# Reordered start-up of the fused attention and expert layer: PE warm-up matmuls, earlier expert-bias work, split W2 load, later Pool constants, per-half first rope product

A Trainium2 kernel in raw Bass, reviewed for correctness before it was run.

## The reference

~~~python
import numpy as np
import jax
import jax.numpy as jnp
def _softmax(x, axis=-1):
    return jax.nn.softmax(x, axis=axis)
def _gelu(x):
    return jax.nn.gelu(x, approximate=True)
def _silu(x):
    return jax.nn.silu(x)
def _sigmoid(x):
    return jax.nn.sigmoid(x)
def _layernorm(x, axis=-1, eps=1e-05):
    m = jnp.mean(x, axis=axis, keepdims=True)
    v = jnp.var(x, axis=axis, keepdims=True)
    return (x - m) / jnp.sqrt(v + eps)
def _scatter_add(tgt, idx, src, axis=0):
    return tgt.at[idx].add(src)
def _segment_sum(src, seg, n):
    return jax.ops.segment_sum(src, seg, n)
kernel_name = 'mk_seq_preln_d1_jaxref_r8_f1b352'
def setup_inputs(seed: int=0):
    np.random.seed(seed)
    _w = jnp.asarray
    def _L0_attn_setup():
        import jax, jax.numpy as jnp
        import numpy as np
        import math
        S = 128
        EPS = 1e-05
        def _rope_seq(x):
            B, L, two, s = x.shape
            half = s // 2
            pos = jnp.arange(L, dtype=jnp.float32)[:, None]
            inv_freq = 10000.0 ** (jnp.arange(half, dtype=jnp.float32) / half)
            sinusoid = pos[..., None] * inv_freq[None, None, :]
            sin = jnp.sin(sinusoid)
            cos = jnp.cos(sinusoid)
            x1, x2 = jnp.split(x, 2, axis=-1)
            return jnp.concatenate([x1 * cos - x2 * sin, x2 * cos + x1 * sin], axis=-1)
        key = jax.random.key(seed)
        ks = jax.random.split(key, 8)
        B, L, D = (8, 128, 128)
        E = 2 * D
        x = jax.random.normal(ks[0], (B, L, D), dtype=jnp.float32)
        g = jnp.ones((1,), dtype=jnp.float32)
        uv_w = jax.random.normal(ks[1], (2 * E + S, D), dtype=jnp.float32) * 0.02
        gamma = jax.random.uniform(ks[2], (2, S), dtype=jnp.float32)
        beta = jax.random.uniform(ks[3], (2, S), dtype=jnp.float32)
        w_rel = jax.random.uniform(ks[4], (2 * L - 1,), dtype=jnp.float32)
        o_w = jax.random.normal(ks[5], (D, E), dtype=jnp.float32) * 0.02
        res_scale = jnp.ones((D,), dtype=jnp.float32)
        return {'x': x, 'g': g, 'uv_w': uv_w, 'gamma': gamma, 'beta': beta, 'w_rel': w_rel, 'o_w': o_w, 'res_scale': res_scale}
    _L0_attn_in = _L0_attn_setup()
    def _L0_ffn_setup():
        import jax, jax.numpy as jnp
        import numpy as np
        B, S, H, F, E, K = (4, 512, 128, 512, 8, 2)
        LN_EPS = 1e-05
        key = jax.random.key(seed)
        kx, kr, k1, k2 = jax.random.split(key, 4)
        x = jax.random.normal(kx, (B, S, H), dtype=jnp.float32)
        gamma = jnp.ones((H,), jnp.float32)
        beta = jnp.zeros((H,), jnp.float32)
        Wr = jax.random.normal(kr, (H, E), jnp.float32) * 0.02
        br = jnp.zeros((E,), jnp.float32)
        W1 = jax.random.normal(k1, (E, H, F), jnp.float32) * (1.0 / np.sqrt(H))
        b1 = jnp.zeros((E, F), jnp.float32)
        W2 = jax.random.normal(k2, (E, F, H), jnp.float32) * (1.0 / np.sqrt(F))
        b2 = jnp.zeros((E, H), jnp.float32)
        return {'x': x, 'gamma': gamma, 'beta': beta, 'Wr': Wr, 'br': br, 'W1': W1, 'b1': b1, 'W2': W2, 'b2': b2}
    _L0_ffn_in = _L0_ffn_setup()
    _d = {'L0_attn_x': _L0_attn_in['x'], 'L0_attn_g': _L0_attn_in['g'], 'L0_attn_uv_w': _L0_attn_in['uv_w'], 'L0_attn_gamma': _L0_attn_in['gamma'], 'L0_attn_beta': _L0_attn_in['beta'], 'L0_attn_w_rel': _L0_attn_in['w_rel'], 'L0_attn_o_w': _L0_attn_in['o_w'], 'L0_attn_res_scale': _L0_attn_in['res_scale'], 'L0_ffn_gamma': _L0_ffn_in['gamma'], 'L0_ffn_beta': _L0_ffn_in['beta'], 'L0_ffn_Wr': _L0_ffn_in['Wr'], 'L0_ffn_br': _L0_ffn_in['br'], 'L0_ffn_W1': _L0_ffn_in['W1'], 'L0_ffn_b1': _L0_ffn_in['b1'], 'L0_ffn_W2': _L0_ffn_in['W2'], 'L0_ffn_b2': _L0_ffn_in['b2']}
    _x0 = _d['L0_attn_x']
    _d['L0_attn_x'] = jax.random.normal(jax.random.fold_in(jax.random.key(seed), 1), (8, 512, 128), dtype=_x0.dtype)
    del _x0
    return _d
def reference(L0_attn_x, L0_attn_g, L0_attn_uv_w, L0_attn_gamma, L0_attn_beta, L0_attn_w_rel, L0_attn_o_w, L0_attn_res_scale, L0_ffn_gamma, L0_ffn_beta, L0_ffn_Wr, L0_ffn_br, L0_ffn_W1, L0_ffn_b1, L0_ffn_W2, L0_ffn_b2):
    def _L0_attn_ref(x, g, uv_w, gamma, beta, w_rel, o_w, res_scale):
        import jax, jax.numpy as jnp
        import numpy as np
        import math
        S = 128
        EPS = 1e-05
        def _rope_seq(x):
            B, L, two, s = x.shape
            half = s // 2
            pos = jnp.arange(L, dtype=jnp.float32)[:, None]
            inv_freq = 10000.0 ** (jnp.arange(half, dtype=jnp.float32) / half)
            sinusoid = pos[..., None] * inv_freq[None, None, :]
            sin = jnp.sin(sinusoid)
            cos = jnp.cos(sinusoid)
            x1, x2 = jnp.split(x, 2, axis=-1)
            return jnp.concatenate([x1 * cos - x2 * sin, x2 * cos + x1 * sin], axis=-1)
        B, L, D = x.shape
        E = (uv_w.shape[0] - S) // 2
        sqrt_s = math.sqrt(S)
        norm = jnp.linalg.norm(x, axis=-1, keepdims=True) * D ** (-0.5)
        xn = x / jnp.maximum(norm, EPS) * g
        uv = jax.nn.silu(xn @ uv_w.T)
        u = uv[..., :E]
        v = uv[..., E:2 * E]
        base = uv[..., 2 * E:]
        base = base[:, :, None, :] * gamma[None, None] + beta
        base = _rope_seq(base)
        q = base[:, :, 0]
        k = base[:, :, 1]
        qk = jnp.einsum('bis,bjs->bij', q, k)
        idx = jnp.arange(L)[None, :] - jnp.arange(L)[:, None] + (L - 1)
        qk = qk + w_rel[idx][None]
        kernel = jnp.square(jax.nn.relu(qk / sqrt_s))
        out = u * jnp.einsum('bij,bje->bie', kernel, v)
        out = out @ o_w.T
        return x * res_scale + out
    def _L0_ffn_ref(x, gamma, beta, Wr, br, W1, b1, W2, b2):
        import jax, jax.numpy as jnp
        import numpy as np
        B, S, H, F, E, K = (4, 512, 128, 512, 8, 2)
        LN_EPS = 1e-05
        residual = x
        mu = jnp.mean(x, axis=-1, keepdims=True)
        var = jnp.var(x, axis=-1, keepdims=True)
        xn = (x - mu) * jax.lax.rsqrt(var + LN_EPS) * gamma + beta
        probs = jax.nn.softmax(xn @ Wr + br, axis=-1)
        scores, idx = jax.lax.top_k(probs, K)
        def expert_fn(w):
            W1_e, b1_e, W2_e, b2_e = w
            return jax.nn.relu(xn @ W1_e + b1_e) @ W2_e + b2_e
        full = jax.lax.map(expert_fn, (W1, b1, W2, b2))
        full = jnp.moveaxis(full, 0, 2)
        c = jnp.einsum('ef,efh->eh', jax.nn.relu(b1), W2) + b2
        c_total = c.sum(axis=0)
        sel_full = jnp.take_along_axis(full, idx[..., None], axis=2)
        c_sel = c[idx]
        output = jnp.sum(scores[..., None] * (sel_full - c_sel + c_total), axis=2)
        return residual + output
    x = L0_attn_x
    x = x + _L0_attn_ref(_layernorm(x, axis=-1), L0_attn_g, L0_attn_uv_w, L0_attn_gamma, L0_attn_beta, L0_attn_w_rel, L0_attn_o_w, L0_attn_res_scale)
    x = x + _L0_ffn_ref(_layernorm(x, axis=-1), L0_ffn_gamma, L0_ffn_beta, L0_ffn_Wr, L0_ffn_br, L0_ffn_W1, L0_ffn_b1, L0_ffn_W2, L0_ffn_b2)
    return x
_drawn_inputs = setup_inputs
def setup_inputs(seed=0):
    import zlib
    import numpy as np
    out = dict(_drawn_inputs(seed))
    spreads = {'L0_attn_res_scale': (1.0, 0.2),
     'L0_ffn_gamma': (1.0, 0.2),
     'L0_ffn_beta': (0.0, 0.1),
     'L0_ffn_br': (0.0, 0.1),
     'L0_ffn_b1': (0.0, 0.1),
     'L0_ffn_b2': (0.0, 0.1)}
    factors = {}
    for name, (base, spread) in spreads.items():
        noise = np.random.default_rng([zlib.crc32(name.encode()), seed]).standard_normal(out[name].shape)
        drawn = base * np.exp(spread * noise) if base else spread * noise
        out[name] = jnp.asarray(drawn.astype(out[name].dtype))
    for name, factor in factors.items():
        out[name] = (out[name] * factor).astype(out[name].dtype)
    return out
~~~

## The kernel before

This version passed the check below.

Parts that the change does not touch are left out, as marked.

~~~python
import concourse.bass as bass
from concourse import mybir
from contextlib import ExitStack
BATCH, L, D, S, E = 8, 512, 128, 128, 256
NE, F, TOPK = 8, 512, 2
P = 128
T = L // P
NT = BATCH * T
ROWS = BATCH * L
REGION = ROWS + P
SLOTS = NE * REGION + P
NSLOT = 16
FIRST, OLD = 5, 6
NA = FIRST * L * TOPK // P - (NE - 1)
NB1 = (OLD * L * TOPK - NA * P + NE * (P - 1)) // P
NB2 = ((OLD + 1) * L * TOPK - NA * P + NE * (P - 1)) // P
LV = 3
NBLK = ROWS * TOPK // P + NE - 1
NB = NBLK - NA
RW = D + 2
NOWHERE = ROWS * TOPK + 808
EPS = 1e-5
POOL_A, POOL0, ROPE, SOFT, TOP, POS = 9, 22, 4, 10, 3, 6
SEG_AT = 8
TABA, TAIL_AT, TABB = 16, 2, 22
HALF = S // 2
PARTS = ((0, 0), (0, 1), (1, 0))
MID_AT, XN_AT, ROUTER_AT, EXP_AT, PREFIX_AT, COUNT_AT = 2, 3, 5, 7, 8, 10
SCATTER_AT, TAILS_AT, ADD_AT, RES_AT = 11, 29, 61, 4
WROW = F + D + T
def build_layer(nc, x, g, uv_w, gamma, beta, w_rel, o_w, res_scale, ffn_gamma, ffn_beta,
                Wr, br, W1, b1, W2, b2, rope_cos, rope_sin, out):
    f32, f32r, u32, i32 = mybir.dt.float32, mybir.dt.float32r, mybir.dt.uint32, mybir.dt.int32
    ALU = mybir.AluOpType
    ACT = mybir.ActivationFunctionType
    AX = mybir.AxisListType.X
    slots = nc.dram_tensor("slots", [SLOTS, RW], f32).ap()
    y2 = nc.dram_tensor("y2", [ROWS * TOPK, D], f32).ap()
    w_long = nc.dram_tensor("w_long", [1, 3 * P], f32).ap()
    NREL = w_rel.shape[1]
    ctx = ExitStack()
    with ctx:
        def sb(name, shape, dt=f32):
            return ctx.enter_context(nc.sbuf_tensor(name, shape, dt))
        def sem(name):
            return ctx.enter_context(nc.semaphore(name))
        def ps(name, shape):
            return ctx.enter_context(nc.psum_tensor(name, shape, f32))
        B_xT, B_m = ps("B_xT", [P, 512]), ps("B_m", [P, 512])
        B_uv, B_S, B_o = ps("B_uv", [P, 1024]), ps("B_S", [P, 2, 512]), ps("B_o", [P, 1024])
        B_T = (B_xT[:, 0:P], B_S[:, 0, 0:P])
        B_h = (B_uv[:, 0:F], B_uv[:, F:2 * F])
        B_y = (B_o[:, 0:D], B_o[:, 512:512 + D])
        ident = sb("ident", [P, P])
        flip = sb("flip", [P, P])
        ones = sb("ones", [P, P])
        before = sb("before", [P, P])
        minus_half = sb("minus_half", [P, 2 * T])
# ... lines 59 to 70 left out
        G = sb("G", [P, 2, 2 * P], f32r)
# ... lines 72 to 74 left out
        g_col = sb("g_col", [P, 1])
        cosT = sb("cosT", [P, L])
        sinT = sb("sinT", [P, L])
        res_rep = sb("res_rep", [P, D])
# ... lines 79 to 82 left out
        W1s = sb("W1s", [P, NE, WROW])
        W2s = sb("W2s", [P, NE * F])
        b1_rows = sb("b1_rows", [NE * T, P])
        b1_min = sb("b1_min", [P, NE * T])
# ... lines 87 to 117 left out
        K = sb("K", [P, T, L])
# ... lines 119 to 164 left out
        blk_s = sb("blk_s", [P, max(NA, NB)])
        blk_r = sb("blk_r", [P, max(NA, NB)])
        row_tab = sb("row_tab", [P, NBLK], i32)
        w_tab = sb("w_tab", [P, NBLK], i32)
        d_tab = sb("d_tab", [P, NBLK], i32)
        xb = sb("xb", [P, NSLOT, RW])
        xbT = sb("xbT", [P, 2, P])
        hT = K[:, 0:2, :]
        W1c = [b[:, :, :].rearrange("p k l -> p (k l)")[:, 0:WROW] for b in (t1, t2, qk, s_rel)]
        yd = sb("yd", [P, 2, D])
        yb = u2[:, :, :].rearrange("p q l -> p (q l)").rearrange("p (n d) -> p n d", n=NSLOT)
        fin = [x_all[:, b * T * TOPK:(b + 1) * T * TOPK, :].rearrange("p (t k) d -> p t k d", k=TOPK) for b in range(4)]
        fin += [w.rearrange("p k l -> p (k l)").rearrange("p (t k d) -> p t k d", t=T, k=TOPK)
                for w in (gbase[:, :, :], th_v[:, :].rearrange("p (k l) -> p k l", k=2))]
        fin += [v2[:, q, :, :].rearrange("p t (k d) -> p t k d", k=TOPK) for q in range(2)]
        s_dve0, s_act0 = sem("setup_dve_step"), sem("table_loaded")
        s_ld_uvw, s_ld_b1, s_ld_small, s_ld_skew = sem("uvw_loaded"), sem("b1_loaded"), sem("small_loaded"), sem("skew_loaded")
        s_w_row, s_ld_rope, s_ld_rep, s_ld_w1 = sem("bias_row_filled"), sem("rope_loaded"), sem("rep_loaded"), sem("w1_loaded")
        s_ld_w2, s_ld_b2 = sem("w2_loaded"), sem("b2_loaded")
        s_ld_g, s_ld_affine, s_ld_last = sem("g_loaded"), sem("ffn_affine_loaded"), sem("last_bias_loaded")
        s_pool0 = sem("pool_constants")
        s_wT_ps, s_wT = sem("weights_transposed_psum"), sem("weights_transposed")
        s_b1_ps, s_b1 = sem("b1T_ps"), sem("b1T_step")
        s_c_ps, s_c_rows, s_d_ps, s_d = sem("c_rows_ps"), sem("c_rows_ready"), sem("d_ps"), sem("d_ready")
        x_loaded = sem("x_loaded")
        ln1_step, ln1_var, ln1_rstd = sem("ln1_step"), sem("ln1_var"), sem("ln1_rstd")
        mr1_ready, rg_ready, xs_ready, z_ready, res_step = sem("mr1_ready"), sem("rg_ready"), sem("xs_ready"), sem("z_ready"), sem("res_step")
        xT_ps, xT_ready, xT_split = sem("xT_ps"), sem("xT_ready"), sem("xT_split")
        proj_ps, silu_done = sem("proj_ps"), sem("silu_done")
        scaled, rope_step = sem("base_scaled"), sem("rope_step")
        s_ps, k_step = sem("scores_ps"), sem("k_step")
        av_ps, gated, ow_ps, x1_ready = sem("av_ps"), sem("gated"), sem("ow_ps"), sem("x1_ready")
        ln2_step, ln2_var, ln2_rstd = sem("ln2_step"), sem("ln2_var"), sem("ln2_rstd")
        sc2_ready, xs2_ready, acc_ready = sem("sc2_ready"), sem("xs2_ready"), sem("acc_ready")
        xn_copied = (sem("xn_copied_even"), sem("xn_copied_odd"))
        xnT_ps, xnT_ready, logit_ps = sem("xnT_ps"), sem("xnT_ready"), sem("logit_ps")
        soft_step, exp_done = sem("softmax_step"), sem("exp_done")
# ... lines 202 to 222 left out
        def tok(b):
            return bass.ds(b * T, T)
        def apart(eng):
            eng.sem_inc(takes_wait[eng.engine], 1)
        def pipeline(eng):
            def at(t):
                return [b if 0 <= b < BATCH else None for b in (t + 2, t + 1, t, t - 1)] + [t]
            for t in range(1, BATCH):
                yield at(t)
        def loads_of(n):
            return 16 * (n // NSLOT + 1)
        def puts_below(k, end):
            return 16 * len(range(k, end, NSLOT))
        def y2_rows(b):
            return y2[b * L * TOPK:(b + 1) * L * TOPK, :].rearrange("(t p k) d -> p t (k d)", p=P, k=TOPK)
        def out_rows(b):
            return out[b, :, :].rearrange("(t p) d -> p t d", p=P)
        def zero_tails(eng, experts):
            for e in experts:
                row = eng.value_load(tail_pos[0:1, e:e + 1], min_val=0, max_val=SLOTS - 2 * P)
                eng.dma_start(slots[bass.ds(row, P), :], zrow[:, :]).then_inc(tails, 16)
        @block.sync
        def _(sp):
            def load_x(b):
                if b > 0:
                    sp.wait_ge(x_loaded, 16 * b)
                sp.dma_start(x_all[:, b * T:(b + 1) * T, :],
                             x[b, :, :].rearrange("(t p) d -> p t d", p=P)).then_inc(x_loaded, 16)
            load_x(0)
            sp.dma_start(uvw_raw[:, :, :], uv_w.rearrange("(c p) d -> p c d", p=P)).then_inc(s_ld_uvw, 16)
            with nc.allow_non_contiguous_dma(reason="128 words each, once"):
                sp.dma_start(g_col[:, :], g.partition_broadcast(P)).then_inc(s_ld_g, 16)
                sp.dma_start(b1_rows[:, :], b1.rearrange("e (c p) -> (e c) p", p=P)).then_inc(s_ld_b1, 16)
                load_x(1)
                sp.dma_start(cosT[:, :], rope_cos).then_inc(s_ld_rope, 16)
                for lo, hi in ((0, HALF), (HALF, 0)):
                    sp.dma_start(sinT[lo:lo + HALF, :], rope_sin[hi:hi + HALF, :]).then_inc(s_ld_rope, 16)
                sp.dma_start(W2s[:, :].rearrange("p (e c d) -> p e c d", e=NE, c=T),
                             W2.rearrange("e (c p) d -> p e c d", p=P)).then_inc(s_ld_w2, 16)
                for rep, vector in ((res_rep, res_scale), (br_rep, br)):
                    sp.dma_start(rep[:, :], vector.partition_broadcast(P)).then_inc(s_ld_rep, 16)
                load_x(2)
                sp.dma_start(wr_sb[:, :], Wr).then_inc(s_ld_affine, 16)
                sp.dma_start(fg_col[:, :], ffn_gamma.rearrange("(d a) -> d a", a=1)).then_inc(s_ld_affine, 16)
                sp.dma_start(fb_col[:, :], ffn_beta.rearrange("(d a) -> d a", a=1)).then_inc(s_ld_affine, 16)
            sp.dma_start(c_rows[NE + 1:2 * NE + 1, :], b2).then_inc(s_ld_b2, 16)
            sp.dma_start(W1s[:, :, 0:F],
                         W1.rearrange("e h f -> h e f")).then_inc(s_ld_w1, 16)
            for b in range(3, BATCH):
                load_x(b)
            sp.wait_ge(s_pool0, POOL0)
            sp.dma_start(slots[NE * REGION:SLOTS, :], zrow[:, :]).then_inc(dump_zeroed, 16)
            def copy_rows(b):
                sp.wait_ge(xs2_ready, b + 1)
                after(sp, scattered[b % 2], 16 * TOPK * T * (b // 2))
                sp.dma_start(rows[:, b % 2, 1, :, 0:D], rows[:, b % 2, 0, :, 0:D]).then_inc(xn_copied[b % 2], 16)
            for b in range(BATCH - 1):
# ... lines 280 to 332 left out
        def _(pool):
            pool.memset(ones[:, :], 1.0).then_inc(s_pool0, 1)
            pool.memset(ident[:, :], 0.0).then_inc(s_pool0, 1)
            pool.memset(eye8[:, :, :], 0.0).then_inc(s_pool0, 1)
            pool.memset(flip[:, :], 0.0).then_inc(s_pool0, 1)
            pool.memset(minus_half[:, :], -0.5).then_inc(s_pool0, 1)
            pool.wait_ge(s_pool0, 5)
            pool.affine_select(out=ident[:, :], in_=ident[:, :], compare_op=ALU.not_equal, fill=1.0,
                               base=0, pattern=[[-1, P]], channel_multiplier=1).then_inc(s_pool0, 1)
            pool.affine_select(out=before[:, :], in_=ones[:, :], compare_op=ALU.is_gt, fill=0.0,
                               base=0, pattern=[[1, P]], channel_multiplier=-1).then_inc(s_pool0, 1)
            pool.affine_select(out=eye8[:, :, :], in_=eye8[:, :, :], compare_op=ALU.not_equal, fill=1.0,
# ... lines 345 to 347 left out
            def later_constants():
# ... lines 349 to 351 left out
                pool.memset(taken[:, 0:1], 0.0).then_inc(s_pool0, 1)
                pool.iota(iota8[:, :], [[1, NE]], 0, 0, allow_small_or_imprecise_dtypes=True).then_inc(s_pool0, 1)
                pool.iota(region8[:, :], [[REGION, NE]], 0, 0, allow_small_or_imprecise_dtypes=True).then_inc(s_pool0, 1)
                pool.iota(blk_id[:, :], [[1, NBLK]], 0, 0, allow_small_or_imprecise_dtypes=True).then_inc(s_pool0, 1)
                pool.iota(blk128[:, :], [[P, NBLK]], 0, 0, allow_small_or_imprecise_dtypes=True).then_inc(s_pool0, 1)
                pool.iota(dest[:, :, :], [[1, TOPK], [TOPK * P, T]], 0, TOPK,
                          allow_small_or_imprecise_dtypes=True).then_inc(s_pool0, 1)
                pool.wait_ge(s_pool0, POOL_A + 9)
                pool.affine_select(out=upto[:, :, :], in_=upto[:, :, :], compare_op=ALU.is_ge, fill=0.0,
# ... lines 361 to 367 left out
                pool.wait_ge(s_pool0, POOL0)
            def ln1_pow(b):
                pool.wait_ge(ln1_var, b + 1)
                after(pool, z_ready, b)
# ... lines 372 to 380 left out
                pool.tensor_tensor(res[:, :, :], z[:, q % 2], x_all[:, tok(b), :], ALU.add).then_inc(res_step, 1)
            def ln2_pow(b):
                pool.wait_ge(ln2_var, b + 1)
                pool.tensor_tensor(rs2[:, :, :], pw2[:, :, :],
                                   minus_half[:, :].rearrange("p (a t) -> p a t", a=2),
                                   ALU.pow).then_inc(ln2_rstd, 1)
            def scatter_tile(b, q, c):
                if c == 0:
                    pool.wait_ge(pos_step, POS * (b + 1))
                    pool.wait_ge(soft_step, SOFT * (b + 1))
                    pool.wait_ge(xn_copied[b % 2], 16 * (b // 2 + 1))
                pool.indirect_dma_start(
                    out=slots, out_offset=bass.IndirectOffsetOnAxis(ap=pos[:, q % 2, c:c + 1], axis=0),
                    in_=rows[:, q % 2, c // T, c % T, :], in_offset=None).then_inc(scattered[b % 2], 16)
            def scatter(b, q):
                for c in range(TOPK * T):
                    scatter_tile(b, q, c)
            ln1_pow(0)
            later_constants()
            ln1_pow(1)
            pool.wait_ge(s_ld_rep, 16 * 2)
            ln1_pow(2)
            residual(0, 0)
            for n, p, a, r, q in pipeline(pool):
                if a is not None and n is not None:
                    residual(a, q)
                if r is not None:
                    ln2_pow(r)
                if n is not None:
                    ln1_pow(n)
                if r is not None and r > 0 and n is not None:
                    scatter(r - 1, q)
                if a == BATCH - 2:
                    residual(a, q)
                    scatter(r - 1, q)
                if a == BATCH - 1:
                    scatter(r - 1, q)
            ln2_pow(BATCH - 1)
# ... lines 419 to 431 left out
        def _(act):
            act.dma_start(w_row[:, 0:NREL], w_rel).then_inc(s_ld_skew, 16)
            act.dma_start(ow_raw[:, :], o_w).then_inc(s_ld_uvw, 16)
            act.wait_ge(s_pool0, 1)
            nc.scalar.activation(xnT[:, 0:1], ones[:, 0:1], ACT.Silu).then_inc(s_act0, 1)
            act.wait_ge(s_w_row, 1)
            act.dma_start(w_long, w_row[:, :]).then_inc(s_ld_skew, 16)
# ... lines 439 to 442 left out
            act.wait_ge(s_ld_skew, 32)
            act.dma_start(w_skew[:, :], bass.AP(tensor=w_long.tensor, offset=0,
                                                ap=[[1, P], [1, 2 * P]])).then_inc(s_ld_skew, 16)
            def evac_xT(b, q):
# ... lines 447 to 449 left out
            def silu(b, n, q):
                act.wait_ge(proj_ps, 3 * b + n + 1)
                if n == 0:
                    after(act, scaled, 2 * b)
                if n == 1:
                    after(act, gated, b - 1)
# ... lines 456 to 488 left out
            def squares(b, j):
                act.wait_ge(s_ps, 4 * b + j + 1)
                after(act, k_step, 8 * b + 2 * j - 2)
                after(act, s_ld_last, 0 if b else 16)
                nc.scalar.activation(s_rel[:, j % 2, :], B_S[:, j % 2, :], ACT.Relu, bias=w_last[:, :]).then_inc(k_step, 1)
                if j == 0:
                    after(act, av_ps, b)
                act.wait_ge(k_step, 8 * b + 2 * j + 1)
                nc.scalar.activation(K[:, j, :], s_rel[:, j % 2, :], ACT.Square).then_inc(k_step, 1)
            def scale_base(b):
# ... lines 499 to 501 left out
                for k in range(2):
                    nc.scalar.activation(gbase[:, k, :], base2[:, :], ACT.Identity, bias=gb[:, 1, k:k + 1],
                                         scale=gb[:, 0, k:k + 1]).then_inc(scaled, 1)
            def residual_of_ffn(i):
                act.wait_ge(sc2_ready, i // T + 1)
# ... lines 507 to 585 left out
                if n + 2 < NBLK:
                    block_input(n + 2)
                if n == XN_AT:
                    evac_xnT(BATCH - 1)
                if n % 2 == 0 and RES_AT <= n < RES_AT + 2 * NT:
                    residual_of_ffn((n - RES_AT) // 2)
                if n == EXP_AT:
                    exps(BATCH - 1)
            for k in range(NSLOT):
                act.wait_ge(blk_stored[k], puts_below(k, NBLK))
            for t in (1, 3):
                act.dma_start(fin[BATCH - 1][:, t].rearrange("p k d -> p (k d)"),
                              y2_rows(BATCH - 1)[:, t, :]).then_inc(late_loaded[t], 16)
            for t in (1, 3):
                act.wait_ge(late_step, 2 * t + 2)
                act.dma_start(out_rows(BATCH - 1)[:, t, :], acc[:, (BATCH - 1) * T + t, :]).then_inc(stored, 16)
        @block.tensor
        def _(te):
            te.wait_ge(s_pool0, POOL_A)
            te.wait_ge(s_ld_uvw, 32)
            for c in range(4):
                last = nc.tensor.transpose(B_uv[:, c * P:(c + 1) * P], uvw_raw[:, c, :], ident[:, :])
            nc.tensor.transpose(B_uv[:, 4 * P:5 * P], uvw_raw[:, 4, :], ident[:, :])
            for c in range(2):
                last = nc.tensor.transpose(B_uv[:, 640 + c * P:768 + c * P], ow_raw[:, c * P:(c + 1) * P], ident[:, :])
            last.then_inc(s_wT_ps, 1)
            te.wait_ge(s_ld_b1, 16)
            nc.tensor.transpose(B_m[:, 0:NE * T], b1_rows[:, :], ident[0:NE * T, 0:NE * T]).then_inc(s_b1_ps, 1)
            def bias_window():
                te.wait_ge(s_ld_skew, 48)
                for s in range(2):
                    d = 1 - s
                    last = nc.tensor.matmul(B_o[:, s * P:(s + 1) * P], w_skew[:, d * P:(d + 1) * P], flip[:, :],
                                            start=True, stop=True)
                last.then_inc(s_wT_ps, 1)
            def constant_rows(experts):
                if 0 in experts:
                    te.wait_ge(s_b1, 4)
                    te.wait_ge(s_ld_w2, 16)
                for e in experts:
                    for c in range(T):
                        i = e * T + c
                        last = nc.tensor.matmul(B_m[0:NE + 1, P:2 * P], b1_cols[:, i, :], W2s[:, i * D:(i + 1) * D],
                                                start=(i == 0), stop=(i == NE * T - 1))
                if NE - 1 in experts:
                    last.then_inc(s_c_ps, 1)
            def constants_of(h):
                if h == 0:
                    te.wait_ge(s_c_rows, 1)
                    te.wait_ge(s_pool0, POOL0)
                    te.wait_ge(s_ld_b2, 16)
                after(te, s_d, h)
                for i in range(4):
                    last = nc.tensor.matmul(B_m[:, i * D:(i + 1) * D], own[:, 4 * h + i, :], c_rows[:, :],
                                            start=True, stop=True)
                last.then_inc(s_d_ps, 1)
            def transpose_x(b):
                after(te, silu_done, 3 * b - 2)
                for t in range(T):
                    te.wait_ge(xs_ready, T * b + t + 1)
                    last = nc.tensor.transpose(B_xT[:, t * P:(t + 1) * P], xs[:, t, :], ident[:, :])
                last.then_inc(xT_ps, 1)
            def project_base(b, q):
                te.wait_ge(xT_split, b + 1)
                for k, (w_part, x_part) in enumerate(PARTS):
                    last = nc.tensor.matmul(B_xT[:, :], uvT[:, w_part, 4 * P:5 * P], xT[:, q % 2, x_part, :],
                                            start=(k == 0), stop=(k == len(PARTS) - 1))
                last.then_inc(proj_ps, 1)
            def project_u(b, q):
                after(te, silu_done, 3 * b)
                for c in range(2):
                    for k, (w_part, x_part) in enumerate(PARTS):
                        last = nc.tensor.matmul(B_uv[:, c * 512:(c + 1) * 512], uvT[:, w_part, c * P:(c + 1) * P],
                                                xT[:, q % 2, x_part, :], start=(k == 0), stop=(k == len(PARTS) - 1))
                last.then_inc(proj_ps, 1)
            def project_v(b, q):
                te.wait_ge(silu_done, 3 * b + 2)
                for t in range(T):
                    for k, (x_part, w_part) in enumerate(PARTS):
                        last = nc.tensor.matmul(B_uv[:, t * E:(t + 1) * E], xT[:, q % 2, x_part, t * P:(t + 1) * P],
                                                uvT[:, w_part, E:2 * E], start=(k == 0), stop=(k == len(PARTS) - 1))
                last.then_inc(proj_ps, 1)
            def scores(b):
                te.wait_ge(rope_step, ROPE * (b + 1))
                for j in range(T):
                    if not isinstance(b, int) or 4 * b + j >= 2:
                        te.wait_ge(k_step, 8 * b + 2 * j - 3)
                    varies = (2 - j) * P
                    last = nc.tensor.matmul(B_S[:, j % 2, :], qk[:, 1, j * P:(j + 1) * P], qk[:, 0, :],
                                            start=True, stop=True)
                    if varies > 0:
                        for part in range(2):
                            last = nc.tensor.matmul(B_S[:, j % 2, L - varies:], ident_r[:, :], G[:, part, 0:varies],
                                                    start=False, stop=(part == 1), skip_group_check=True)
                    last.then_inc(s_ps, 1)
            def attend(b, q, tiles):
# ... lines 682 to 691 left out
            def output(b):
                te.wait_ge(gated, b + 1)
                for t in range(T):
                    for c in range(2):
                        last = nc.tensor.matmul(B_o[:, t * P:(t + 1) * P], go[:, c, t * P:(t + 1) * P], owT[:, c, :],
                                                start=(c == 0), stop=(c == 1))
                last.then_inc(ow_ps, 1)
            def transpose_xn(b, q):
# ... lines 700 to 703 left out
                for t in range(T):
                    last = nc.tensor.transpose(B_m[:, t * P:(t + 1) * P], rows[:, q % 2, 0, t, 0:D], ident[:, :])
                last.then_inc(xnT_ps, 1)
            def router(b):
                te.wait_ge(xnT_ready, b + 1)
                for t in range(T):
                    last = nc.tensor.matmul(B_m[:, t * NE:(t + 1) * NE], xnT[:, t * P:(t + 1) * P], wr_sb[:, :],
                                            start=True, stop=True)
                last.then_inc(logit_ps, 1)
            def prefix(b):
                te.wait_ge(top_step, TOP * (b + 1))
                nc.tensor.matmul(B_m[:, 0:T * NE], before_r[:, :], sel[:, :, :], start=True, stop=False)
                for t in range(T - 1):
                    nc.tensor.matmul(B_m[:, (t + 1) * NE:T * NE], ones_r[:, :],
                                     sel[:, t, :].unsqueeze(1).broadcast_to([P, T - 1 - t, NE]),
                                     start=False, stop=False, skip_group_check=True)
                last = nc.tensor.matmul(B_m[:, 0:T * NE], ones_r[:, :], selcum[:, :].unsqueeze(1).broadcast_to([P, T, NE]),
                                        start=False, stop=True)
                last.then_inc(prefix_ps, 1)
            def count(i, batches):
                te.wait_ge(pos_step, POS * batches)
                nc.tensor.matmul(B_m[:, 0:NE], ones_r[:, :], selcum[:, :], start=True, stop=True).then_inc(cnt_ps, 1)
            def block_rows(n):
                te.wait_ge(blk_loaded[n % NSLOT], loads_of(n))
# ... lines 728 to 730 left out
                if n == 1:
                    te.wait_ge(k_step, 8 * BATCH - 3)
                nc.tensor.transpose(B_T[n % 2], xb[:, n % NSLOT, 0:D], ident[:, :]).then_inc(xbT_ps, 1)
            def hidden(n):
                te.wait_ge(W1c_ready, n + 1)
                te.wait_ge(xbT_ready, n + 1)
                after(te, h_ready, n - 1)
                for c in range(T):
                    last = nc.tensor.matmul(B_h[n % 2][:, c * P:(c + 1) * P], W1c[n % 4][:, c * P:(c + 1) * P],
                                            xbT[:, n % 2, :], start=True, stop=True)
                last.then_inc(h_ps, 1)
            def expert_out(n):
                w = te.value_load(w_tab[0:1, n:n + 1], min_val=0, max_val=(NE - 1) * F)
                te.wait_ge(h_ready, n + 1)
                after(te, yd_ready, n - 1)
                if n == 0:
                    te.wait_ge(x1_ready, BATCH)
                for c in range(T):
                    last = nc.tensor.matmul(B_y[n % 2], hT[:, n % 2, c * P:(c + 1) * P],
                                            W2s[:, bass.ds(w + c * D, D)], start=(c == 0), stop=(c == T - 1))
                last.then_inc(y_ps, 1)
            transpose_x(0)
            bias_window()
            te.wait_ge(s_wT, 2)
            project_base(0, 0)
            project_u(0, 0)
            constant_rows((0, 1))
            project_v(0, 0)
            constant_rows((2,))
            te.wait_ge(s_wT, 4)
            scores(0)
            transpose_x(1)
            constant_rows((3, 4))
            project_base(1, 1)
            project_u(1, 1)
            constant_rows((5, 6, 7))
            attend(0, 0, (0, 1))
            constants_of(0)
            transpose_x(2)
            attend(0, 0, (2,))
            constants_of(1)
            attend(0, 0, (3,))
            project_v(1, 1)
            project_base(2, 2)
            output(0)
            for n, p, a, r, q in pipeline(te):
                if a == BATCH - 2:
# ... lines 778 to 827 left out
        def _(dve):
            def chain(s, total, b):
                count = [0]
                def link(ins, wait=True):
                    count[0] += 1
                    assert count[0] <= total
# ... lines 834 to 839 left out
            def scan_constants():
                dve.wait_ge(s_pool0, POOL_A)
                cp(ones_r[:, :], ones[:, :])
                cp(before_r[:, :], before[:, :])
                ts(selcum[:, :], ones[:, 0:NE], 0.0, None, ALU.mult).then_inc(s_dve0, 1)
            def bias_row():
                dve.wait_ge(s_ld_skew, 16)
                cp(w_row[:, NREL:], w_row[:, NREL - 1:NREL].broadcast_to([1, 3 * P - NREL])).then_inc(s_w_row, 1)
            def weights_high():
                dve.wait_ge(s_wT_ps, 1)
                cp(uvT[:, 0, :], B_uv[:, 0:640]).then_inc(s_wT, 1)
            def weights_low():
                dve.wait_ge(s_wT, 1)
                tt(uvT[:, 1, :], B_uv[:, 0:640], uvT[:, 0, :].bitcast(f32), ALU.subtract)
                cp(owT[:, :, :], B_uv[:, 640:896].rearrange("p (c d) -> p c d", c=2)).then_inc(s_wT, 1)
            def expert_bias():
                dve.wait_ge(s_b1_ps, 1)
                ts(d_b1[:, :, D:D + T], B_m[:, 0:NE * T].rearrange("p (e c) -> p e c", e=NE), -1.0, None,
                   ALU.mult).then_inc(s_b1, 1)
                ts(b1_min[:, :], B_m[:, 0:NE * T], 0.0, None, ALU.min).then_inc(s_b1, 1)
                ts(b1_cols[:, :, NE:NE + 1].rearrange("p i m -> p (i m)"), B_m[:, 0:NE * T], 0.0, None,
                   ALU.max).then_inc(s_b1, 1)
                dve.wait_ge(s_b1, 2)
# ... lines 863 to 866 left out
            def bias_window():
                dve.wait_ge(s_wT_ps, 2)
                cp(ident_r[:, :], ident[:, :])
                dve.wait_ge(s_ld_last, 16)
                ts(G[:, 0, :], B_o[:, 0:2 * P], w_last[:, :], None, ALU.subtract).then_inc(s_wT, 1)
# ... lines 872 to 882 left out
                    last = nc.vector.bn_aggr(mv1[:, t, :], st1[:, t, :])
                link(last)
                ts(pw1[:, 0, :], mv1[:, :, 1], EPS, None, ALU.add)
                link(ts(c1[:, :], mv1[:, :, 1], EPS * EPS, EPS ** 3, ALU.mult, ALU.add))
                tt(pw1[:, 1, :], mv1[:, :, 1], c1[:, :], ALU.max).then_inc(ln1_var, 1)
            def ln1_apply(b):
                dve.wait_ge(ln1_rstd, b + 1)
                after(dve, z_ready, b)
                stt(mr1[:, :], mv1[:, :, 0], -1.0, rs1[:, 0, :], ALU.mult, ALU.mult).then_inc(mr1_ready, 1)
                after(dve, xs_ready, T * b)
                ts(rg[:, :], rs1[:, 1, :], g_col[:, :], None, ALU.mult).then_inc(rg_ready, 1)
                dve.wait_ge(rg_ready, 2 * b + 1)
                stt(mrg[:, :], mv1[:, :, 0], -1.0, rg[:, :], ALU.mult, ALU.mult).then_inc(rg_ready, 1)
            def xT_rest(b, q):
                dve.wait_ge(xT_ready, b + 1)
                tt(xT[:, q % 2, 1, :], B_xT[:, :], xT[:, q % 2, 0, :].bitcast(f32), ALU.subtract).then_inc(xT_split, 1)
            both = [P, 2, L]
            def rope_cos(b):
                dve.wait_ge(s_ld_rope, 48)
                dve.wait_ge(scaled, 2 * b + 2)
                after(dve, rope_step, ROPE * b)
                tt(t1[:, :, :], gbase[:, :, :], cosT[:, :].unsqueeze(1).broadcast_to(both),
                   ALU.mult).then_inc(rope_step, 1)
            def rope_sin(b):
                after(dve, rope_step, ROPE * b)
                dve.wait_ge(scaled, 2 * b + 2)
                for lo, hi in ((0, HALF), (HALF, 0)):
                    tt(t2[lo:lo + HALF, :, :], gbase[hi:hi + HALF, :, :],
                       sinT[hi:hi + HALF, :].unsqueeze(1).broadcast_to([HALF, 2, L]), ALU.mult).then_inc(rope_step, 1)
            def rope_sum(b):
                dve.wait_ge(rope_step, ROPE * b + 3)
                after(dve, s_ps, 4 * b)
                tt(qk[:, :, :], t1[:, :, :], t2[:, :, :], ALU.add).then_inc(rope_step, 1)
            def gate(b, q):
                dve.wait_ge(av_ps, b + 1)
                after(dve, ow_ps, b)
                tt(go[:, :, :], B_o[:, :].rearrange("p (c l) -> p c l", c=2),
# ... lines 920 to 946 left out
            def logits(b):
                link = chain(soft_step, SOFT, b)
                dve.wait_ge(logit_ps, b + 1)
                link(tt(lg[:, :, 0:NE], B_m[:, 0:T * NE].rearrange("p (t e) -> p t e", t=T),
                        br_rep[:, :].unsqueeze(1).broadcast_to([P, T, NE]), ALU.add))
                for t in range(T):
# ... lines 953 to 958 left out
                link(last)
                return link
            def softmax(b, q, link):
                dve.wait_ge(exp_done, b + 1)
# ... lines 963 to 1051 left out
            def table_b():
                count = [0]
                def tab(ins):
                    count[0] += 1
                    ins.then_inc(tabB_step, 1)
                    dve.wait_ge(tabB_step, count[0])
                    return count[0]
                pns = [P, NB, LV * NE]
                dve.wait_ge(cnt_ps, 4)
                tab(cp(cnt[:, :], B_m[:, 0:NE]))
                assert tab(tt(tail_pos[:, :], cnt[:, :], region8[:, :], ALU.add)) == TAIL_AT
                tab(ts(cnt_i[:, 0, :], cnt[:, :], float(P - 1), None, ALU.add))
# ... lines 1064 to 1095 left out
                tt(hT[:, n % 2, :].rearrange("p (c r) -> p c r", c=T), B_h[n % 2].rearrange("p (c r) -> p c r", c=T),
                   W1c[n % 4][:, F + D:F + D + T].unsqueeze(2).broadcast_to([P, T, P]), ALU.max).then_inc(h_ready, 1)
            def expert_sum(n):
                dve.wait_ge(y_ps, n + 1)
                after(dve, y_ready, n - 1)
                tt(yd[:, n % 2, :], B_y[n % 2], W1c[n % 4][:, F:F + D], ALU.add).then_inc(yd_ready, 1)
            def add_choice(i):
                b, k = i // TOPK, i % TOPK
                a = acc[:, b * T:(b + 1) * T, :]
                if k == 0:
                    dve.wait_ge(acc_ready, T * (b + 1))
                    dve.wait_ge(fin_loaded[b], 16)
                else:
                    dve.wait_ge(fin_step, i)
                tt(a, a, fin[b][:, :, k, :], ALU.add).then_inc(fin_step, 1)
            bias_row()
            ln1_stats(0)
            scan_constants()
            weights_high()
            dve.wait_ge(s_ld_g, 16)
            ln1_apply(0)
            weights_low()
            expert_bias()
            xT_rest(0, 0)
            bias_window()
            ln1_stats(1)
            rope_cos(0)
            rope_sin(0)
            ln1_apply(1)
            rope_sum(0)
            ln1_stats(2)
            xT_rest(1, 1)
            ln1_apply(2)
            rope_cos(1)
            dve.wait_ge(s_c_ps, 1)
            cp(c_rows[0:NE + 1, :], B_m[0:NE + 1, P:2 * P]).then_inc(s_c_rows, 1)
            rope_sin(1)
            rope_sum(1)
            xT_rest(2, 2)
            gate(0, 0)
            ln2_stats(0)
# ... lines 1137 to 1208 left out
_INS = ["L0_attn_x", "L0_attn_g", "L0_attn_uv_w", "L0_attn_gamma", "L0_attn_beta", "L0_attn_w_rel",
# ... lines 1210 to 1217 left out
def kernel(**inputs):
# ... lines 1219 to 1225 left out
    args = [nc.dram_tensor(name, a.shape, mybir.dt.from_np(a.dtype), kind="ExternalInput").ap()
            for name, a in arrays.items()]
    out = nc.dram_tensor("out", (BATCH, L, D), mybir.dt.float32, kind="ExternalOutput").ap()
# ... lines 1229 to 1232 left out
~~~

## The change

The change shortens the start of the kernel. Twelve dummy fp32 matmuls raise the PE clock while the first loads are in flight. The small `b1` transpose and its Vector work move ahead of the weight transposes, and W2 arrives in two pieces so the expert constant rows can begin early. Pool computes `ln1_pow(1)` first and leaves the constants needed later until the first rope is finished. The first `rope_cos` starts on each half of `gbase` as soon as ScalarE has produced it.

~~~diff
--- before.py
+++ after.py
@@ -21,8 +21,9 @@
 NOWHERE = ROWS * TOPK + 808
 EPS = 1e-5
 POOL_A, POOL0, ROPE, SOFT, TOP, POS = 9, 22, 4, 10, 3, 6
 SEG_AT = 8
+WARM = 12
 TABA, TAIL_AT, TABB = 16, 2, 22
 HALF = S // 2
 PARTS = ((0, 0), (0, 1), (1, 0))
 MID_AT, XN_AT, ROUTER_AT, EXP_AT, PREFIX_AT, COUNT_AT = 2, 3, 5, 7, 8, 10
@@ -179,9 +180,9 @@
         fin += [v2[:, q, :, :].rearrange("p t (k d) -> p t k d", k=TOPK) for q in range(2)]
         s_dve0, s_act0 = sem("setup_dve_step"), sem("table_loaded")
         s_ld_uvw, s_ld_b1, s_ld_small, s_ld_skew = sem("uvw_loaded"), sem("b1_loaded"), sem("small_loaded"), sem("skew_loaded")
         s_w_row, s_ld_rope, s_ld_rep, s_ld_w1 = sem("bias_row_filled"), sem("rope_loaded"), sem("rep_loaded"), sem("w1_loaded")
-        s_ld_w2, s_ld_b2 = sem("w2_loaded"), sem("b2_loaded")
+        s_ld_w2_first, s_ld_w2, s_ld_b2 = sem("w2_first_loaded"), sem("w2_loaded"), sem("b2_loaded")
         s_ld_g, s_ld_affine, s_ld_last = sem("g_loaded"), sem("ffn_affine_loaded"), sem("last_bias_loaded")
         s_pool0 = sem("pool_constants")
         s_wT_ps, s_wT = sem("weights_transposed_psum"), sem("weights_transposed")
         s_b1_ps, s_b1 = sem("b1T_ps"), sem("b1T_step")
@@ -250,16 +251,19 @@
                              x[b, :, :].rearrange("(t p) d -> p t d", p=P)).then_inc(x_loaded, 16)
             load_x(0)
             sp.dma_start(uvw_raw[:, :, :], uv_w.rearrange("(c p) d -> p c d", p=P)).then_inc(s_ld_uvw, 16)
             with nc.allow_non_contiguous_dma(reason="128 words each, once"):
+                sp.dma_start(b1_rows[:, :], b1.rearrange("e (c p) -> (e c) p", p=P)).then_inc(s_ld_b1, 16)
                 sp.dma_start(g_col[:, :], g.partition_broadcast(P)).then_inc(s_ld_g, 16)
-                sp.dma_start(b1_rows[:, :], b1.rearrange("e (c p) -> (e c) p", p=P)).then_inc(s_ld_b1, 16)
+                def load_W2(lo, hi, loaded):
+                    sp.dma_start(W2s[:, lo * F:hi * F].rearrange("p (e c d) -> p e c d", e=hi - lo, c=T),
+                                 W2[lo:hi].rearrange("e (c p) d -> p e c d", p=P)).then_inc(loaded, 16)
+                load_W2(0, 2, s_ld_w2_first)
                 load_x(1)
                 sp.dma_start(cosT[:, :], rope_cos).then_inc(s_ld_rope, 16)
                 for lo, hi in ((0, HALF), (HALF, 0)):
                     sp.dma_start(sinT[lo:lo + HALF, :], rope_sin[hi:hi + HALF, :]).then_inc(s_ld_rope, 16)
-                sp.dma_start(W2s[:, :].rearrange("p (e c d) -> p e c d", e=NE, c=T),
-                             W2.rearrange("e (c p) d -> p e c d", p=P)).then_inc(s_ld_w2, 16)
+                load_W2(2, NE, s_ld_w2)
                 for rep, vector in ((res_rep, res_scale), (br_rep, br)):
                     sp.dma_start(rep[:, :], vector.partition_broadcast(P)).then_inc(s_ld_rep, 16)
                 load_x(2)
                 sp.dma_start(wr_sb[:, :], Wr).then_inc(s_ld_affine, 16)
@@ -395,10 +399,11 @@
             def scatter(b, q):
                 for c in range(TOPK * T):
                     scatter_tile(b, q, c)
             ln1_pow(0)
+            ln1_pow(1)
+            pool.wait_ge(rope_step, ROPE)
             later_constants()
-            ln1_pow(1)
             pool.wait_ge(s_ld_rep, 16 * 2)
             ln1_pow(2)
             residual(0, 0)
             for n, p, a, r, q in pipeline(pool):
@@ -600,18 +605,21 @@
                 act.wait_ge(late_step, 2 * t + 2)
                 act.dma_start(out_rows(BATCH - 1)[:, t, :], acc[:, (BATCH - 1) * T + t, :]).then_inc(stored, 16)
         @block.tensor
         def _(te):
+            te.wait_ge(s_pool0, 1)
+            for i in range(WARM):
+                nc.tensor.matmul(B_S[:, 0, 0:P], ones[:, :], ones[:, :], start=True, stop=True)
             te.wait_ge(s_pool0, POOL_A)
+            te.wait_ge(s_ld_b1, 16)
+            nc.tensor.transpose(B_m[:, 0:NE * T], b1_rows[:, :], ident[0:NE * T, 0:NE * T]).then_inc(s_b1_ps, 1)
             te.wait_ge(s_ld_uvw, 32)
             for c in range(4):
                 last = nc.tensor.transpose(B_uv[:, c * P:(c + 1) * P], uvw_raw[:, c, :], ident[:, :])
             nc.tensor.transpose(B_uv[:, 4 * P:5 * P], uvw_raw[:, 4, :], ident[:, :])
             for c in range(2):
                 last = nc.tensor.transpose(B_uv[:, 640 + c * P:768 + c * P], ow_raw[:, c * P:(c + 1) * P], ident[:, :])
             last.then_inc(s_wT_ps, 1)
-            te.wait_ge(s_ld_b1, 16)
-            nc.tensor.transpose(B_m[:, 0:NE * T], b1_rows[:, :], ident[0:NE * T, 0:NE * T]).then_inc(s_b1_ps, 1)
             def bias_window():
                 te.wait_ge(s_ld_skew, 48)
                 for s in range(2):
                     d = 1 - s
@@ -620,8 +628,10 @@
                 last.then_inc(s_wT_ps, 1)
             def constant_rows(experts):
                 if 0 in experts:
                     te.wait_ge(s_b1, 4)
+                    te.wait_ge(s_ld_w2_first, 16)
+                if 2 in experts:
                     te.wait_ge(s_ld_w2, 16)
                 for e in experts:
                     for c in range(T):
                         i = e * T + c
@@ -748,16 +758,17 @@
                 for c in range(T):
                     last = nc.tensor.matmul(B_y[n % 2], hT[:, n % 2, c * P:(c + 1) * P],
                                             W2s[:, bass.ds(w + c * D, D)], start=(c == 0), stop=(c == T - 1))
                 last.then_inc(y_ps, 1)
+            constant_rows((0,))
             transpose_x(0)
             bias_window()
             te.wait_ge(s_wT, 2)
             project_base(0, 0)
             project_u(0, 0)
-            constant_rows((0, 1))
+            constant_rows((1,))
+            constant_rows((2,))
             project_v(0, 0)
-            constant_rows((2,))
             te.wait_ge(s_wT, 4)
             scores(0)
             transpose_x(1)
             constant_rows((3, 4))
@@ -897,9 +908,15 @@
                 dve.wait_ge(xT_ready, b + 1)
                 tt(xT[:, q % 2, 1, :], B_xT[:, :], xT[:, q % 2, 0, :].bitcast(f32), ALU.subtract).then_inc(xT_split, 1)
             both = [P, 2, L]
             def rope_cos(b):
-                dve.wait_ge(s_ld_rope, 48)
+                if b == 0:
+                    dve.wait_ge(s_ld_rope, 48)
+                    for k in range(2):
+                        dve.wait_ge(scaled, k + 1)
+                        last = tt(t1[:, k, :], gbase[:, k, :], cosT[:, :], ALU.mult)
+                    last.then_inc(rope_step, 1)
+                    return
                 dve.wait_ge(scaled, 2 * b + 2)
                 after(dve, rope_step, ROPE * b)
                 tt(t1[:, :, :], gbase[:, :, :], cosT[:, :].unsqueeze(1).broadcast_to(both),
                    ALU.mult).then_inc(rope_step, 1)
@@ -1110,13 +1127,13 @@
                 tt(a, a, fin[b][:, :, k, :], ALU.add).then_inc(fin_step, 1)
             bias_row()
             ln1_stats(0)
             scan_constants()
-            weights_high()
+            expert_bias()
             dve.wait_ge(s_ld_g, 16)
             ln1_apply(0)
+            weights_high()
             weights_low()
-            expert_bias()
             xT_rest(0, 0)
             bias_window()
             ln1_stats(1)
             rope_cos(0)
~~~

## The check

The check is the build for the chip, then a run in the instruction-level simulator with its race detector on. The run must end, and the outputs must be finite and agree with the reference within bounds. The ways it can end:

A. it passes
B. a data race: two accesses to the same memory (SBUF, PSUM or DRAM) that nothing orders, a PSUM bank conflict among them
C. a semaphore race: a wait that different increments can meet, or an increment or clear that is not ordered with a wait and can change what the wait sees
D. deadlock or hang: instructions wait on each other for ever, whether the build finds the cycle, the simulator stops, or the run times out
E. NaN or inf turns up in an output or on the way
F. wrong values: finite, but they differ from the reference by more than the check allows
G. a read of memory that was never written or still holds another tile's data, or an access out of bounds
H. the build refuses the kernel: no space, an operand or instruction that the hardware rules do not allow, or a check of the builder such as low-precision accumulation
I. the chip stops the program with an error

## The review, before the run

**Pool reordering (deadlock).** Pool now runs `ln1_pow(0)`, `ln1_pow(1)`, `pool.wait_ge(rope_step, ROPE)`, then `later_constants()`.
- `rope_step` reaches 4 from `rope_cos(0)` (1), `rope_sin(0)` (2) and `rope_sum(0)` (1).
- On the Vector queue `ln1_apply(1)` stands before `rope_sum(0)` and needs `ln1_rstd` at 2. Pool issues `ln1_pow(1)` before its new wait, so this does not close a cycle.
- `ln1_pow(1)` needs `ln1_var` at 2 and `z_ready` at 1, as it did before.
- Outside Pool, visible waits on `POOL0` are the SP dump after all `load_x` calls and PE `constants_of(0)` after `scores(0)`. Neither precedes `rope_sum(0)`.
- `scan_constants` and the PE start wait only for `POOL_A`. The first nine Pool increments cover `ident`, `before`, `eye8` and, by count, `flip`.

**Ordering that came for free.** `ln1_rstd` at 2 used to imply that the later constants existed, and it no longer does. Vector next passes `ln1_apply(2)`, which needs `ln1_rstd` at 3, and Pool signals that after its own `pool.wait_ge(s_pool0, POOL0)`. Between the two stand only `rope_sum(0)`, `ln1_stats(2)` and `xT_rest(1, 1)`, none of which uses `iota8`, `region8` or `dest`. PE guards `own` explicitly.

**PE and Vector start.**
- PE transposes `b1` into `B_m`, then the weights into `B_uv`, and then waits in `constant_rows((0,))` for `s_b1` at 4.
- Vector reaches `expert_bias` needing only `s_ld_skew`, `x_loaded`, `POOL_A` and `s_b1_ps`, all available without a later PE step.
- `weights_high` and `weights_low` follow `ln1_apply(0)`, and `s_wT` still counts 1, 2, then 4 after `bias_window`.
- `project_u(0)` overwrites `B_uv` only after `te.wait_ge(s_wT, 2)`, past all three Vector reads.

**`B_m` accumulation.** The group starts at `i == 0` and stops at `i == 31`, in the order 0, 1, 2, 3–4, 5–7. Vector's `B_m` reads finish before `s_b1` reaches 4, so the bank is free. Between the pieces PE writes only `B_xT`, `B_o`, `B_uv` and `B_S`. No other `start=True` reaches the `B_m` bank, so its written-bits survive, as the Trainium skill's PSUM page requires of an open group.

**Warm-up matmuls.** They read `ones` after `te.wait_ge(s_pool0, 1)`. That is the first Pool increment, and ScalarE already relies on the same wait. They write `B_S[:, 0, 0:P]`, which no other engine touches until `s_ps`. `scores(0)` opens with `start=True`, so the value 128 is discarded. Repeated writes come from one engine in program order; the skill's TensorE page says matmuls complete in that order.

**W2.** `load_W2(0, 2, …)` fills columns 0 to 1023, exactly experts 0 and 1. The second load fills 1024 to 4095. The two semaphores are separate, each waited at 16. Expert 1 is covered by expert 0's wait, and expert 2 adds the other. `expert_out` runs on PE after both. The source and destination views agree as `p e c d`. `W2[lo:hi]` indexes one axis of three, which ordinary slicing allows.

**`rope_cos(0)`.** `scaled` rises once per half in order, so waiting for `k + 1` covers `gbase[:, k, :]`. Only the second product signals, keeping `rope_step` at 4 per batch. The first product precedes it on the in-order Vector queue, the pattern already used for `pw1[:, 0, :]` before `ln1_var`. Operands are all `[P, L]` from partition 0. Later batches inherit the `s_ld_rope` wait.

**Loads and numerics.** The `b1_rows` and `g_col` loads swap order on separate semaphores. One semaphore is added. The arithmetic is unchanged.

**Least trusted place:** `pool.wait_ge(rope_step, ROPE)` ahead of `later_constants()`. A `POOL0` wait in an omitted ScalarE or Vector line before the first rope would hang the kernel. `eye8` is built in the early group, which suggests `expert_bias` has no such wait.

A 0.88, B 0.03, C 0.01, D 0.04, E 0.005, F 0.01, G 0.01, H 0.01, I 0.005
Forecast: A.

## The result

The version passed the check. It also gave the right result on a Trainium2 chip.

## An earlier try

An earlier version of this change failed with a semaphore race:

~~~text
SemaphoreRace: PE (I-4039) waits for semaphore $110 w2_loaded >= 16, which can be met by SP (I-56) (incremented it to 16) and also by SP (I-62) (incremented it to 32): on hardware the wait may pass after either.
~~~

From that version to this one:

~~~diff
--- before.py
+++ after.py
@@ -175,19 +175,19 @@
         yd = sb("yd", [P, 2, D])
         yb = u2[:, :, :].rearrange("p q l -> p (q l)").rearrange("p (n d) -> p n d", n=NSLOT)
         fin = [x_all[:, b * T * TOPK:(b + 1) * T * TOPK, :].rearrange("p (t k) d -> p t k d", k=TOPK) for b in range(4)]
         fin += [w.rearrange("p k l -> p (k l)").rearrange("p (t k d) -> p t k d", t=T, k=TOPK)
                 for w in (gbase[:, :, :], th_v[:, :].rearrange("p (k l) -> p k l", k=2))]
         fin += [v2[:, q, :, :].rearrange("p t (k d) -> p t k d", k=TOPK) for q in range(2)]
         s_dve0, s_act0 = sem("setup_dve_step"), sem("table_loaded")
         s_ld_uvw, s_ld_b1, s_ld_small, s_ld_skew = sem("uvw_loaded"), sem("b1_loaded"), sem("small_loaded"), sem("skew_loaded")
         s_w_row, s_ld_rope, s_ld_rep, s_ld_w1 = sem("bias_row_filled"), sem("rope_loaded"), sem("rep_loaded"), sem("w1_loaded")
-        s_ld_w2, s_ld_b2 = sem("w2_loaded"), sem("b2_loaded")
+        s_ld_w2_first, s_ld_w2, s_ld_b2 = sem("w2_first_loaded"), sem("w2_loaded"), sem("b2_loaded")
         s_ld_g, s_ld_affine, s_ld_last = sem("g_loaded"), sem("ffn_affine_loaded"), sem("last_bias_loaded")
         s_pool0 = sem("pool_constants")
         s_wT_ps, s_wT = sem("weights_transposed_psum"), sem("weights_transposed")
         s_b1_ps, s_b1 = sem("b1T_ps"), sem("b1T_step")
         s_c_ps, s_c_rows, s_d_ps, s_d = sem("c_rows_ps"), sem("c_rows_ready"), sem("d_ps"), sem("d_ready")
         x_loaded = sem("x_loaded")
         ln1_step, ln1_var, ln1_rstd = sem("ln1_step"), sem("ln1_var"), sem("ln1_rstd")
         mr1_ready, rg_ready, xs_ready, z_ready, res_step = sem("mr1_ready"), sem("rg_ready"), sem("xs_ready"), sem("z_ready"), sem("res_step")
         xT_ps, xT_ready, xT_split = sem("xT_ps"), sem("xT_ready"), sem("xT_split")
@@ -248,27 +248,27 @@
                 if b > 0:
                     sp.wait_ge(x_loaded, 16 * b)
                 sp.dma_start(x_all[:, b * T:(b + 1) * T, :],
                              x[b, :, :].rearrange("(t p) d -> p t d", p=P)).then_inc(x_loaded, 16)
             load_x(0)
             sp.dma_start(uvw_raw[:, :, :], uv_w.rearrange("(c p) d -> p c d", p=P)).then_inc(s_ld_uvw, 16)
             with nc.allow_non_contiguous_dma(reason="128 words each, once"):
                 sp.dma_start(b1_rows[:, :], b1.rearrange("e (c p) -> (e c) p", p=P)).then_inc(s_ld_b1, 16)
                 sp.dma_start(g_col[:, :], g.partition_broadcast(P)).then_inc(s_ld_g, 16)
-                def load_W2(lo, hi):
+                def load_W2(lo, hi, loaded):
                     sp.dma_start(W2s[:, lo * F:hi * F].rearrange("p (e c d) -> p e c d", e=hi - lo, c=T),
-                                 W2[lo:hi].rearrange("e (c p) d -> p e c d", p=P)).then_inc(s_ld_w2, 16)
-                load_W2(0, 2)
+                                 W2[lo:hi].rearrange("e (c p) d -> p e c d", p=P)).then_inc(loaded, 16)
+                load_W2(0, 2, s_ld_w2_first)
                 load_x(1)
                 sp.dma_start(cosT[:, :], rope_cos).then_inc(s_ld_rope, 16)
                 for lo, hi in ((0, HALF), (HALF, 0)):
                     sp.dma_start(sinT[lo:lo + HALF, :], rope_sin[hi:hi + HALF, :]).then_inc(s_ld_rope, 16)
-                load_W2(2, NE)
+                load_W2(2, NE, s_ld_w2)
                 for rep, vector in ((res_rep, res_scale), (br_rep, br)):
                     sp.dma_start(rep[:, :], vector.partition_broadcast(P)).then_inc(s_ld_rep, 16)
                 load_x(2)
                 sp.dma_start(wr_sb[:, :], Wr).then_inc(s_ld_affine, 16)
                 sp.dma_start(fg_col[:, :], ffn_gamma.rearrange("(d a) -> d a", a=1)).then_inc(s_ld_affine, 16)
                 sp.dma_start(fb_col[:, :], ffn_beta.rearrange("(d a) -> d a", a=1)).then_inc(s_ld_affine, 16)
             sp.dma_start(c_rows[NE + 1:2 * NE + 1, :], b2).then_inc(s_ld_b2, 16)
             sp.dma_start(W1s[:, :, 0:F],
                          W1.rearrange("e h f -> h e f")).then_inc(s_ld_w1, 16)
@@ -623,21 +623,21 @@
                 te.wait_ge(s_ld_skew, 48)
                 for s in range(2):
                     d = 1 - s
                     last = nc.tensor.matmul(B_o[:, s * P:(s + 1) * P], w_skew[:, d * P:(d + 1) * P], flip[:, :],
                                             start=True, stop=True)
                 last.then_inc(s_wT_ps, 1)
             def constant_rows(experts):
                 if 0 in experts:
                     te.wait_ge(s_b1, 4)
+                    te.wait_ge(s_ld_w2_first, 16)
+                if 2 in experts:
                     te.wait_ge(s_ld_w2, 16)
-                if 2 in experts:
-                    te.wait_ge(s_ld_w2, 32)
                 for e in experts:
                     for c in range(T):
                         i = e * T + c
                         last = nc.tensor.matmul(B_m[0:NE + 1, P:2 * P], b1_cols[:, i, :], W2s[:, i * D:(i + 1) * D],
                                                 start=(i == 0), stop=(i == NE * T - 1))
                 if NE - 1 in experts:
                     last.then_inc(s_c_ps, 1)
             def constants_of(h):
                 if h == 0:
~~~

## Which parts matter

Each of these was run through the same check:

- the change without its part at lines 254 to 261 (from `sp.dma_start(g_col[:, :], g.partition_broadcast(P)).then_inc(s_ld_g, 1`) of the kernel before: deadlocked ("DeadlockException: Deadlock detected! / simulate(): machine quiescent with 46 timeline(s) still parked — deadlock: /   core 0 I-1427: parked on SemWait { wait: SyncWait { sync_type: semaphore, id: 127, ant_name: Some("ln1_var"), wait_mode: sem_ge_imm, wait_value: Some(2), wait_reg: None }, receive_overhead_ns: 8 }")
- the change without its part at lines 399 to 605 (from `later_constants()`) of the kernel before: deadlocked ("DeadlockException: Deadlock detected! / simulate(): machine quiescent with 9 timeline(s) still parked — deadlock: /   core 0 I-1448: parked on SemWait { wait: SyncWait { sync_type: semaphore, id: 127, ant_name: Some("ln1_var"), wait_mode: sem_ge_imm, wait_value: Some(2), wait_reg: None }, receive_overhead_ns: 8 }")

## Why

**W2 in two pieces.** An earlier try put both loads on `s_ld_w2`, with a wait at 16 for experts 0 and 1 and another at 32. It failed: the wait on `w2_loaded` at 16 could be met by either of two SP loads. The two are issued without a wait of one on the other, so a count of 16 does not say which piece has landed. The present version gives each load its own semaphore. `load_W2(0, 2, s_ld_w2_first)` fills columns 0 to 1023. `load_W2(2, NE, s_ld_w2)` fills 1024 to 4095. `constant_rows` waits for the first at expert 0 and for the second at expert 2. Expert 1 follows on the same PE stream. `expert_out` also comes later on PE, so both waits lie before it.

**The load hunk and its waits go together.** With lines 254 to 261 left out, the single W2 load raises only `s_ld_w2`, and nothing raises `s_ld_w2_first`. In PE order, `constant_rows((0,))` stands before `transpose_x(0)`. In Vector order, `xT_rest(0, 0)` stands before `ln1_stats(1)`. PE therefore stays at `te.wait_ge(s_ld_w2_first, 16)` and the first x is never transposed. Vector then stays at `xT_rest(0, 0)`, and `ln1_var` never reaches 2. The tool printed that wait, which is Pool's in `ln1_pow(1)`.

**Moving the `b1` transpose.** The other run leaves out lines 399 to 605. The range seems to take away Pool's new order, the warm-up matmuls and the new transpose into `B_m`, while keeping the deletion of the old transpose, which lies further down; that version is not printed. With no transpose, nothing raises `s_b1_ps`. On Vector, `expert_bias()` stands before `ln1_apply(0)` and `ln1_stats(1)`, so Vector stops at `dve.wait_ge(s_b1_ps, 1)`. Pool again waits for `ln1_var` at 2, as printed. Restoring the old place instead should not hang, because the weight transposes before it need only loads and constants (not run).

**Pool's new wait.** On Vector, `ln1_apply(1)` stands before `rope_sum(0)` and needs `ln1_rstd` at 2. On Pool, `ln1_pow(1)` stands before `pool.wait_ge(rope_step, ROPE)`, so Pool gives that increment first. With the wait moved above `ln1_pow(1)`, Pool would wait for `rope_sum(0)` while Vector waited for Pool (not run).

**First rope product.** The two halves are separate writes, each after its own `scaled` count, and only the second signals. Both run in order on Vector, and batch 0 still gives 1 + 2 + 1 = 4 increments. An increment on each half would make it 5 and shift every later `rope_step` count (not run).

**`B_m` and the warm-up.** Expert 0 starts the accumulation only after `te.wait_ge(s_b1, 4)`, when the increments on Vector's visible reads of the `b1` transpose have arrived. In the printed PE code nothing else writes that bank before expert 7 closes the group. A `start=True` there, on the group's partition quadrant, would clear the written-bits of the open group, as the Trainium skill's PSUM page explains, and the group's next matmul would overwrite the partial sum instead of adding to it (not run). The warm-up results in `B_S` are discarded because `scores(0)` opens with `start=True`.

**Not settled.** The two runs show that halves of the change depend on each other. They do not show that the warm-up, Pool's wait or the split rope product is needed. No timing is shown, so the gain is open. Some waits lie in omitted lines.

## On a chip

The reported chip run gave the right result, so what stays open is other timings of the DMA loads: the Trainium skill's DMA page says a load's semaphore climbs engine by engine, and that two loads sharing one can pass a wait early. With separate semaphores each waited to 16, the code closes that for W2. Whether the twelve warm-up matmuls raise the PE clock in time is shown by nothing here.

## The review in hindsight

The review was right. The deciding steps were two. "The two semaphores are separate, each waited at 16" is exactly the point on which the earlier try failed. The Pool trace placed `ln1_pow(1)` before the new wait and `ln1_apply(1)` before `rope_sum(0)`, which rules out the most likely cycle.

It also asked what `ln1_rstd` at 2 used to guarantee by the way, and found that no Vector instruction in that gap reads the late constants. That is the right question when a producer is moved down its queue.

It did not say why a shared W2 semaphore would have failed. It rightly listed Vector's needs at `expert_bias` as "all available without a later PE step", and the bullet before it put the `b1` transpose first on PE, but it did not say that this transpose is what raises `s_b1_ps`. The run that left out that part of the change hung, most likely at that wait. Neither point affects the verdict. The place it named as least trusted held.

## What to carry to other kernels

When one load is split in two, the pieces are issued without a wait of one on the other, and the first piece is to be used early, give each piece its own semaphore; a shared count short of the total then cannot say which piece landed, as the earlier try showed and the Trainium skill's DMA page explains. When a producer is moved or a wait gets a new semaphore, check that the matching increment is in the same version: both runs with a part left out hung and printed a wait on `ln1_var`, a semaphore that the missing part does not itself raise. Trace back from the printed wait through each engine's program order to the first increment that never comes.
